# A change to a kernel

A Trainium2 kernel in Tile for eight cores. Each change is traced through the code before it is run; then its result is given, and at the end why.

## The inputs

From the reference program:

~~~python
kernel_name = 'mk_adj_resnorm_d2_adj_r2_6a0649'
~~~

The reference program's inputs, by name, type and shape, before any split over the cores:

~~~text
x: bfloat16 [2048, 256]
adj: bfloat16 [2048, 2048]
L1_gnn_W_sa: bfloat16 [256, 256]
L1_gnn_a_sa: bfloat16 [1, 512]
L1_gnn_W_gcnb: bfloat16 [256, 256]
L1_gnn_b_gcnb: bfloat16 [256]
L1_gnn_Wa: bfloat16 [1, 512]
L1_gnn_ba: bfloat16 [1]
L1_gnn_Wb: bfloat16 [1, 512]
L1_gnn_bb: bfloat16 [1]
~~~

## The kernel

This version passes the check below.

~~~python
from concourse import bass, mybir
from concourse.libnrt import PhysicalAddress, get_dma_mask_from_physical, logical_to_physical_core_id
F32 = mybir.dt.float32
BF16 = mybir.dt.bfloat16
ALU = mybir.AluOpType
ACT = mybir.ActivationFunctionType
ENG = mybir.EngineType
PSUM = bass.MemoryType.PSUM
GROUPS = [list(range(8))]
BIG = 1e30
D = 256
def input_shard_spec():
    return {"adj": (("core_a", "core_b", "hbm"), None)}
def kernel(tc, ins, outs):
    nc = tc.nc
    x, adj = ins["x"], ins["adj"]
    W_sa, a_sa = ins["L1_gnn_W_sa"], ins["L1_gnn_a_sa"]
    W_g, b_g = ins["L1_gnn_W_gcnb"], ins["L1_gnn_b_gcnb"]
    Wa, ba, Wb, bb = ins["L1_gnn_Wa"], ins["L1_gnn_ba"], ins["L1_gnn_Wb"], ins["L1_gnn_bb"]
    out = outs[0]
    V, S, G, T = nc.vector, nc.scalar, nc.gpsimd, nc.tensor
    AX = mybir.AxisListType.X
    with tc.tile_pool(name="c", bufs=1) as cp, tc.tile_pool(name="w", bufs=2) as wp, tc.tile_pool(
        name="ps", bufs=1, space=PSUM
    ) as pp, tc.manual_schedule(engines={ENG.PE, ENG.DVE, ENG.Activation, ENG.SP, ENG.Pool}):
        a0c = [cp.tile([128, 512], BF16, name=f"a0c{c}") for c in range(4)]
        a1h = [cp.tile([128, 1024], BF16, name=f"a1h{c}") for c in range(2)]
        a_nat = [[a[:] for a in a0c], [a1h[c // 2][:, (c % 2) * 512 : (c % 2 + 1) * 512] for c in range(4)]]
        m_nat = [[cp.tile([128, 512], BF16, name=f"m_nat{t}{c}") for c in range(4)] for t in range(2)]
        x_sb = [cp.tile([128, 4, 257], BF16, name=f"x_sb{c}") for c in range(4)]
        x_loc = cp.tile([128, 2, D], BF16, name="x_loc")
        wsa = cp.tile([128, 2, D], BF16, name="wsa")
        wsaT = cp.tile([128, 2, D], BF16, name="wsaT")
        wg = cp.tile([128, 2, 258], BF16, name="wg")
        wr2 = cp.tile([128, 2, 2], BF16, name="wr2")
        bg_row = cp.tile([1, 258], BF16, name="bg_row")
        a_row = cp.tile([1, 512], BF16, name="a_row")
        a_rep = cp.tile([128, 4, 128], BF16, name="a_rep")
        ones_m = cp.tile([128, 128], BF16, name="ones_m")
        ident = cp.tile([128, 128], BF16, name="ident")
        eps = cp.tile([128, 2], F32, name="eps")
        NH = cp.tile([128, 1], F32, name="NH")
        warm = cp.tile([128, 512], BF16, name="warm")
        dummy = cp.tile([128, 1], F32, name="dummy")
        at = cp.tile([128, 16, 256], BF16, name="at")
        nt = cp.tile([128, 16, 256], BF16, name="nt")
        bigm = cp.tile([128, 16, 256], BF16, name="bigm")
        et = cp.tile([128, 16, 256], BF16, name="et")
        x1p = [cp.tile([128, 258], BF16, name=f"x1p{t}") for t in range(2)]
        x1a = [cp.tile([128, 8, 130], BF16, name=f"x1a{t}") for t in range(2)]
        x1b = [cp.tile([128, 8, 128], BF16, name=f"x1b{t}") for t in range(2)]
        x1t = cp.tile([128, 2, 256], BF16, name="x1t")
        sr = [cp.tile([128, 8, 1], F32, name=f"sr{t}") for t in range(2)]
        nsr = [cp.tile([128, 8, 1], F32, name=f"nsr{t}") for t in range(2)]
        wl_rep = cp.tile([128, 2, 128], BF16, name="wl_rep")
        pe = cp.tile([128, 2], F32, name="pe")
        uA = cp.tile([128, 2, 256], BF16, name="uA")
        uE = cp.tile([128, 2, 256], BF16, name="uE")
        o_loc = [cp.tile([128, D], BF16, name=f"o_loc{t}") for t in range(2)]
        og = [cp.tile([128, 8, D], BF16, name=f"og{t}") for t in range(2)]
        V.memset(warm[:], 0.0)
        for c in range(4):
            V.memset(x_sb[c][:, :, 256:257], 1.0)
        V.memset(eps[:], 1e-5)
        V.memset(NH[:], -0.5)
        V.memset(og[1][:], 0.0)
        xv = x.rearrange("(c q p) d -> c p q d", p=128, q=4)
        def load_a0(eng, c):
            eng.dma_start(a_nat[0][c], adj[0:128, c * 512 : (c + 1) * 512])
        def load_a1(eng, c):
            eng.dma_start(a1h[c][:], adj[128:256, c * 1024 : (c + 1) * 1024])
        def load_x(eng, c):
            eng.dma_start(x_sb[c][:, :, 0:256], xv[c])
        load_a0(nc.sync, 0)
        load_a0(S, 2)
        load_a0(nc.sync, 1)
        load_a0(S, 3)
        S.activation(dummy[:], eps[:, 0:1], ACT.Sqrt)
        load_a1(nc.sync, 0)
        load_a1(nc.sync, 1)
        load_x(nc.sync, 0)
        load_x(nc.sync, 1)
        nc.sync.dma_start(wsa[:], W_sa.rearrange("(k p) d -> p k d", p=128))
        load_x(nc.sync, 2)
        load_x(nc.sync, 3)
        pid = nc.sync.partition_id()
        nc.sync.dma_start(x_loc[:], x[bass.ds(pid * 256, 256), :].rearrange("(t p) d -> p t d", t=2))
        G.dma_start(a_row[:], a_sa[:, :])
        G.memset(ident[:], 1.0)
        G.affine_select(
            out=ident[:], in_=ident[:], pattern=[[1, 128]], compare_op=ALU.is_equal, fill=0.0, base=0,
            channel_multiplier=-1,
        )
        G.memset(ones_m[:], 1.0)
        G.memset(og[0][:], 0.0)
        coll = tc.collective(
            replica_groups=GROUPS,
            shared_outs=[x1a[0][:], x1b[0][:], x1a[1][:], x1b[1][:], og[0][:], og[1][:]], sems=5,
        )
        cc = coll.__enter__()
        nc.sync.dma_start(wg[:, :, 0:256], W_g.rearrange("(k p) d -> p k d", p=128))
        with nc.allow_non_contiguous_dma(reason="tiny"):
            for n, W in ((0, Wa), (1, Wb)):
                wv = W.rearrange("o (h k p) -> (o p) h k", p=128, k=2)
                nc.sync.dma_start(wg[:, :, 256 + n], wv[:, 0, :])
                nc.sync.dma_start(wr2[:, :, n], wv[:, 1, :])
            nc.sync.dma_start(bg_row[:, 0:256], b_g.rearrange("(o n) -> o n", o=1))
            nc.sync.dma_start(bg_row[:, 256:257], ba.rearrange("(o n) -> o n", o=1))
            nc.sync.dma_start(bg_row[:, 257:258], bb.rearrange("(o n) -> o n", o=1))
        def bank(name, tag="tr", dt=F32):
            return pp.tile([128, 512], dt, name=name, tag=tag, bufs=5 if tag == "tr" else 1)
        def warmup(n, w):
            for _ in range(n):
                T.matmul(w, warm[:, 0:128], warm[:, 0 : w.shape[-1]], start=True, stop=True, skip_group_check=True)
        trs, trs_at = {}, {}
        def a_tr(t, g, tag="tr", eng=S):
            tr = bank(f"tr{t}{g}", tag)
            trs[t, g] = tr
            for q in range(4):
                T.matmul(
                    tr[:, q * 128 : (q + 1) * 128], a_nat[t][g][:, q * 128 : (q + 1) * 128], ident[:],
                    start=(q == 0), stop=(q == 3), skip_group_check=True,
                )
            js, sl = slice(4 * g, 4 * g + 4), slice(t * 128, (t + 1) * 128)
            trs_at[t, g] = lambda e: (e.copy if e is S else e.tensor_copy)(
                at[:, js, sl], tr[:].rearrange("p (q i) -> p q i", q=4)
            )
            if eng is not None:
                trs_at[t, g](eng)
        def m_tr(t, g, eng):
            tr = trs[t, g]
            for q in range(4):
                T.matmul(
                    tr[:, q * 128 : (q + 1) * 128], m_nat[t][g][:, q * 128 : (q + 1) * 128], dg[t][:],
                    start=False, stop=(q == 3), skip_group_check=True,
                )
            js, sl = slice(4 * g, 4 * g + 4), slice(t * 128, (t + 1) * 128)
            src = tr[:].rearrange("p (q i) -> p q i", q=4)
            if eng is S:
                S.copy(nt[:, js, sl], src)
            else:
                V.tensor_copy(nt[:, js, sl], src)
        def mm1(t, g):
            for q in range(4):
                j = 4 * g + q
                T.matmul(
                    acc[t][:, 0:257], nt[:, j, t * 128 : (t + 1) * 128], x_sb[g][:, q, :],
                    start=(j == 0), stop=(j == 15),
                )
        cn = [cp.tile([128, 4], F32, name=f"cn{t}") for t in range(2)]
        dg = [cp.tile([128, 128], BF16, name=f"dg{t}") for t in range(2)]
        rr = [cp.tile([128, 1], F32, name=f"rr{t}") for t in range(2)]
        def count(t, c):
            V.tensor_scalar(
                out=m_nat[t][c][:], in0=a_nat[t][c], scalar1=0.0, scalar2=0.0, op0=ALU.is_gt, op1=ALU.add,
                accum_out=cn[t][:, c : c + 1],
            )
        def ratio(t):
            cj = wp.tile([128, 4], F32, name="cj")
            cm = wp.tile([128, 1], F32, name="cm")
            V.tensor_scalar(
                out=cj[:], in0=cn[t][:], scalar1=2.5e-25, scalar2=0.0, op0=ALU.max, op1=ALU.add, accum_out=cm[:]
            )
            G.tensor_tensor(out=rr[t][:], in0=cm[:], in1=NH[:], op=ALU.pow)
        def diag(t):
            V.tensor_scalar(out=dg[t][:], in0=ident[:], scalar1=rr[t][:], scalar2=None, op0=ALU.mult)
        def big(t, g, eng=V):
            js, sl = slice(4 * g, 4 * g + 4), slice(t * 128, (t + 1) * 128)
            eng.tensor_scalar(
                out=bigm[:, js, sl], in0=at[:, js, sl], scalar1=0.0, scalar2=BIG, op0=ALU.is_equal, op1=ALU.mult
            )
        def ln1(t, fill=()):
            fill = list(fill)
            w = wp.tile([128, D], F32, name="w")
            deg = acc[t][:, 256:257]
            V.scalar_tensor_tensor(
                out=w[:], in0=x_loc[:, t, :], scalar=deg, in1=acc[t][:, 0:256], op0=ALU.mult, op1=ALU.add
            )
            e2 = wp.tile([128, 1], F32, name="e2")
            V.tensor_scalar(out=e2[:], in0=deg, scalar1=deg, scalar2=1e-5, op0=ALU.mult, op1=ALU.mult)
            st = wp.tile([128, 6], F32, name="st")
            mv = wp.tile([128, 2], F32, name="mv")
            V.bn_stats(out=st[:], in_=w[:])
            if fill:
                fill.pop(0)()
            V.bn_aggr(out=mv[:], in_=st[:])
            sd = wp.tile([128, 1], F32, name="sd")
            S.activation(sd[:], mv[:, 1:2], ACT.Sqrt, bias=e2[:])
            dot = wp.tile([128, 1], F32, name="dot")
            junk = wp.tile([128, D], F32, name="junk")
            V.scalar_tensor_tensor(
                out=junk[:], in0=w[:], scalar=mv[:, 0:1], in1=mi[:, 0:256], op0=ALU.subtract, op1=ALU.mult,
                accum_out=dot[:],
            )
            rs = wp.tile([128, 1], F32, name="rs")
            V.reciprocal(rs[:], sd[:])
            V.tensor_scalar(out=x1p[t][:, 0:1], in0=dot[:], scalar1=rs[:], scalar2=None, op0=ALU.mult)
            V.tensor_scalar(
                out=x1p[t][:, 2:258], in0=w[:], scalar1=mv[:, 0:1], scalar2=rs[:], op0=ALU.subtract, op1=ALU.mult
            )
            V.scalar_tensor_tensor(
                out=x1p[t][:, 1:2], in0=dot[:], scalar=rs[:], in1=x1p[t][:, 0:1], op0=ALU.mult, op1=ALU.subtract
            )
        incs = {}
        def send(s, dst, src):
            incs[s] = incs.get(s, 0) + cc.remote_dma_broadcast_einops(
                dst, src, remote_sem=cc.sems[s], repeat="R p f -> S p R f"
            )
        def left_a(t):
            sl = slice(t * 128, (t + 1) * 128)
            tx = bank("tx", dt=BF16)
            for k in range(2):
                T.transpose(tx[:, k * 128 : (k + 1) * 128], x1p[t][:, 2 + k * 128 : 130 + k * 128], ident[:])
            (S.copy if t == 0 else V.tensor_copy)(x1t[:, :, sl], tx[:, 0:256].rearrange("p (k i) -> p k i", k=2))
        def left_b(t):
            for k in range(2):
                T.matmul(
                    mi[:, 256 + t * 128 : 384 + t * 128], wl_rep[:, k, :], x1t[:, k, t * 128 : (t + 1) * 128],
                    start=(k == 0), stop=(k == 1), skip_group_check=True,
                )
        wps = bank("wps", "acc0")
        warmup(4, wps[:])
        warmup(1, wps[:, 0:128])
        arp = bank("arp", "acc0")
        for g in (0, 2, 1, 3):
            a_tr(0, g)
            count(0, g)
        ratio(0)
        for b in range(4):
            T.matmul(
                arp[:, b * 128 : (b + 1) * 128], a_row[0:1, b * 128 : (b + 1) * 128], ones_m[0:1, :],
                start=(b == 0), stop=(b == 3), skip_group_check=True,
            )
        S.copy(a_rep[:], arp[:].rearrange("p (q i) -> p q i", q=4))
        count(1, 0)
        diag(0)
        big(0, 0, G)
        a_tr(1, 0, eng=None)
        a_tr(1, 1, "mi", eng=None)
        count(1, 1)
        count(1, 2)
        a_tr(1, 2, "acc1", eng=None)
        m_tr(0, 0, S)
        m_tr(0, 1, V)
        m_tr(0, 2, S)
        m_tr(0, 3, S)
        count(1, 3)
        ratio(1)
        big(0, 1, G)
        big(0, 2, G)
        acc = [bank("acc0", "acc0"), None]
        mm1(0, 0)
        a_tr(1, 3, eng=None)
        trs_at[1, 0](V)
        trs_at[1, 1](V)
        trs_at[1, 2](S)
        mm1(0, 1)
        wtp = bank("wtp", "tr", BF16)
        for b in range(2):
            for k in range(2):
                T.transpose(
                    wtp[:, (2 * b + k) * 128 : (2 * b + k + 1) * 128], wsa[:, k, b * 128 : (b + 1) * 128], ident[:]
                )
        trs_at[1, 3](S)
        S.copy(wsaT[:], wtp[:].rearrange("p (b d) -> p b d", b=2))
        mm1(0, 2)
        diag(1)
        m_tr(1, 0, V)
        m_tr(1, 1, S)
        m_tr(1, 2, S)
        mm1(0, 3)
        m_tr(1, 3, S)
        acc[1] = bank("acc1", "acc1")
        mi = bank("mi", "mi")
        for b in range(2):
            T.matmul(mi[:, 0:256], a_rep[:, 2 + b, :], wsaT[:, b, :], start=(b == 0), stop=(b == 1))
        ln1(0, [lambda: big(0, 3)])
        mm1(1, 0)
        mm1(1, 1)
        mm1(1, 2)
        mm1(1, 3)
        send(0, x1a[0][:], x1p[0][:, 0:130])
        send(1, x1b[0][:], x1p[0][:, 130:258])
        left_a(0)
        wlp = bank("wlp")
        for k in range(2):
            for b in range(2):
                T.matmul(
                    wlp[:, k * 128 : (k + 1) * 128], wsaT[:, b, k * 128 : (k + 1) * 128], a_rep[:, b, :],
                    start=(b == 0), stop=(b == 1),
                )
        S.copy(wl_rep[:], wlp[:, 0:256].rearrange("p (k d) -> p k d", k=2))
        UE = [bank("UE0"), bank("UE1")]
        fbs = [bank("fb0"), bank("fb1")]
        for t in range(2):
            T.matmul(fbs[t][:, 0:258], ones_m[0:1, :], bg_row[:], start=True, stop=False, skip_group_check=True)
        left_b(0)
        warmup(2, UE[0][:])
        UA = bank("UA", "acc0")
        def xs(t, r, k):
            return x1a[t][:, r, 2:130] if k == 0 else x1b[t][:, r, :]
        def mma(t, k, r):
            T.matmul(
                UA[:, k * 256 : (k + 1) * 256], xs(t, r, k), at[:, 2 * r + t, :],
                start=(t == 0 and r == 0 and k == 0), stop=(t == 1 and r == 7), skip_group_check=True,
            )
        def mme(t, h, r):
            ev = et[:, 2 * r + t, h * 128 : (h + 1) * 128]
            for k in range(2):
                T.matmul(
                    UE[h][:, k * 128 : (k + 1) * 128], xs(t, r, k), ev,
                    start=(t == 0 and r == 0 and k == 0), stop=(t == 1 and r == 7), skip_group_check=True,
                )
            T.matmul(
                UE[h][:, 256:257], ev, ones_m[:, 0:1], start=False, stop=(t == 1 and r == 7), skip_group_check=True
            )
        def escale(t):
            V.tensor_tensor(out=sr[t][:], in0=x1a[t][:, :, 0:1], in1=x1a[t][:, :, 1:2], op=ALU.add)
            V.tensor_scalar(out=nsr[t][:], in0=sr[t][:], scalar1=-0.01, scalar2=None, op0=ALU.mult)
        def escore(t, r):
            j = 2 * r + t
            sc = wp.tile([128, 256], F32, name="sc", bufs=4)
            V.scalar_tensor_tensor(
                out=sc[:], in0=mi[:, 256:512], scalar=sr[t][:, r, :], in1=bigm[:, j, :], op0=ALU.add, op1=ALU.max
            )
            S.activation(et[:, j, :], sc[:], ACT.Exp, bias=nsr[t][:, r, :], scale=-0.99)
        cc.wait_inc(cc.sems[0], incs[0], acquire=[x1a[0][:]])
        cc.wait_inc(cc.sems[1], incs[1], acquire=[x1b[0][:]])
        for r in range(8):
            mma(0, 0, r)
        ln1(1, [lambda: big(1, 0)])
        S.activation(dummy[:], eps[:, 0:1], ACT.Exp)
        send(2, x1a[1][:], x1p[1][:, 0:130])
        send(2, x1b[1][:], x1p[1][:, 130:258])
        cc.wait_inc(cc.sems[2], incs[2], acquire=[x1a[1][:], x1b[1][:]])
        big(1, 1)
        left_a(1)
        escale(0)
        for r in range(3):
            mma(0, 1, r)
        left_b(1)
        for r in range(3, 8):
            mma(0, 1, r)
        slc = bank("slc", "acc1")
        for t in range(2):
            for k in range(2):
                T.matmul(
                    slc[:, t : t + 1], x1t[:, k, t * 128 : (t + 1) * 128], wl_rep[:, k, 0:1],
                    start=(t == 0 and k == 0), stop=(k == 1), skip_group_check=True,
                )
        S.activation(pe[:], slc[:, 0:2], ACT.Exp, scale=0.01)
        escore(0, 0)
        escore(0, 1)
        big(1, 2)
        escore(0, 2)
        escore(0, 3)
        big(1, 3)
        for r in range(4, 8):
            escore(0, r)
        for t in range(2):
            for k in range(2):
                T.matmul(
                    fbs[t][:, 256:258], x1t[:, k, t * 128 : (t + 1) * 128], wr2[:, k, :], start=False, stop=False,
                    skip_group_check=True,
                )
        for r in range(2):
            for h in range(2):
                mme(0, h, r)
        for k in range(2):
            for r in range(8):
                mma(1, k, r)
        escale(1)
        for r in range(3):
            escore(1, r)
        S.copy(uA[:], UA[:].rearrange("p (k i) -> p k i", k=2))
        for r in range(2, 8):
            for h in range(2):
                mme(0, h, r)
        for r in range(3, 8):
            escore(1, r)
        t1s, sgs = [], []
        for t in range(2):
            sl = slice(t * 128, (t + 1) * 128)
            for k in range(2):
                T.matmul(
                    fbs[t][:, 0:258], uA[:, k, sl], wg[:, k, :], start=False, stop=(k == 1), skip_group_check=True
                )
            th = wp.tile([128, 2], F32, name="th")
            S.activation(th[:], fbs[t][:, 256:258], ACT.Tanh, scale=0.5)
            sg = wp.tile([128, 2], F32, name="sg")
            V.tensor_scalar(out=sg[:], in0=th[:], scalar1=0.5, scalar2=0.5, op0=ALU.mult, op1=ALU.add)
            sgs.append(sg)
        for t in range(2):
            t1 = wp.tile([128, D], F32, name="t1")
            S.activation(t1[:], fbs[t][:, 0:256], ACT.Copy, scale=sgs[t][:, 1:2])
            t1s.append(t1)
        for r in range(4):
            for h in range(2):
                mme(1, h, r)
        for h in range(2):
            for r in range(4, 8):
                mme(1, h, r)
        fas, cas, y2s, mvs, rss = [], [], [None, None], [None, None], [None, None]
        for t in range(2):
            sl = slice(t * 128, (t + 1) * 128)
            S.copy(uE[:, :, sl], UE[t][:, 0:256].rearrange("p (k i) -> p k i", k=2))
            fa = bank("fa", "acc1" if t == 0 else "acc0")
            for k in range(2):
                T.matmul(fa[:, 0:256], uE[:, k, sl], wsa[:, k, :], start=(k == 0), stop=(k == 1))
            fas.append(fa)
        def weight(t):
            den = wp.tile([128, 1], F32, name="den")
            V.scalar_tensor_tensor(
                out=den[:], in0=pe[:, t : t + 1], scalar=1e-5, in1=UE[t][:, 256:257], op0=ALU.mult, op1=ALU.add
            )
            rden = wp.tile([128, 1], F32, name="rden")
            V.reciprocal(rden[:], den[:])
            ca = wp.tile([128, 1], F32, name="ca")
            V.tensor_tensor(out=ca[:], in0=rden[:], in1=sgs[t][:, 0:1], op=ALU.mult)
            cas.append(ca)
        def mix(t):
            t2 = wp.tile([128, D], F32, name="t2")
            V.scalar_tensor_tensor(
                out=t2[:], in0=fas[t][:, 0:256], scalar=cas[t][:], in1=t1s[t][:], op0=ALU.mult, op1=ALU.add
            )
            t3 = wp.tile([128, D], F32, name="t3")
            S.activation(t3[:], t2[:], ACT.Tanh, scale=0.5)
            y2s[t] = t3
        def moments(t):
            y2 = wp.tile([128, D], F32, name="y2")
            V.scalar_tensor_tensor(
                out=y2[:], in0=y2s[t][:], scalar=0.5, in1=x1p[t][:, 2:258], op0=ALU.mult, op1=ALU.add
            )
            y2s[t] = y2
            st = wp.tile([128, 6], F32, name="st2")
            mv = wp.tile([128, 2], F32, name="mv2")
            V.bn_stats(out=st[:], in_=y2[:])
            V.bn_aggr(out=mv[:], in_=st[:])
            mvs[t] = mv
            rs = wp.tile([128, 1], F32, name="rs2")
            rss[t] = rs
            if t == 0:
                v = wp.tile([128, 1], F32, name="v2")
                V.tensor_scalar(out=v[:], in0=mv[:, 1:2], scalar1=1e-5, scalar2=None, op0=ALU.add)
                G.tensor_tensor(out=rs[:], in0=v[:], in1=NH[:], op=ALU.pow)
            else:
                sd = wp.tile([128, 1], F32, name="sd2")
                S.activation(sd[:], mv[:, 1:2], ACT.Sqrt, bias=eps[:, 0:1])
                V.reciprocal(rs[:], sd[:])
        def finish(t):
            V.tensor_scalar(
                out=o_loc[t][:], in0=y2s[t][:], scalar1=mvs[t][:, 0:1], scalar2=rss[t][:], op0=ALU.subtract,
                op1=ALU.mult,
            )
        weight(0)
        mix(0)
        weight(1)
        moments(0)
        mix(1)
        S.activation(dummy[:], eps[:, 0:1], ACT.Sqrt)
        finish(0)
        moments(1)
        finish(1)
        for arm in tc.SwitchCoreId([ENG.Pool]):
            me = arm.logical % 8
            dst = logical_to_physical_core_id(arm.logical - me, arm.node_id_4, trn_type="TRN2")
            pa = PhysicalAddress.from_phys(dst, node_id=arm.node_id_4)
            mask = get_dma_mask_from_physical(arm.pa.phys % 128, dst)
            for t in range(2):
                cc.remote_dma(
                    og[t][:, me, :], o_loc[t][:], remote_sem=cc.sems[3 + t], pid=pa.pnc, routing_id=pa.rid,
                    dma_engine_mask=mask,
                )
            if me == 0:
                total = 0
                for r in range(8):
                    src = logical_to_physical_core_id(arm.logical - me + r, arm.node_id_4, trn_type="TRN2")
                    total += bin(get_dma_mask_from_physical(src, dst)).count("1")
                for t in range(2):
                    cc.wait_inc(cc.sems[3 + t], total, acquire=[og[t][:]])
        coll.__exit__(None, None, None)
        ov = out.rearrange("(r t p) d -> t p r d", p=128, t=2)
        for t in range(2):
            nc.sync.dma_start(ov[t], og[t][:])
~~~

## The check

Each version is built for the chip and then run in the instruction-level simulator with its race detector on. The run must end, and the outputs must be finite and agree with the reference within bounds. A version can fail by a data race, a semaphore race, a deadlock, NaN or inf, wrong values, a read of memory that it has not written, or a refusal by the build. The simulator fills memory that was never written with NaN and refuses most reads of bytes that still belong to an earlier tile. Tile gives a tile its slot at its first write; tiles of one tag take their slots in the order in which the code first writes them, while other ready work may be reordered; a deadlock over slots is found when the kernel is built.

## Change 1, to the kernel above

~~~diff
--- before.py
+++ after.py
@@ -44,7 +44,9 @@
         dummy = cp.tile([128, 1], F32, name="dummy")
         at = cp.tile([128, 16, 256], BF16, name="at")
         nt = cp.tile([128, 16, 256], BF16, name="nt")
-        bigm = cp.tile([128, 16, 256], BF16, name="bigm")
+        edge = cp.tile([128, 16, 256], BF16, name="edge")
+        eraw = cp.tile([128, 4, 2, 256], BF16, name="eraw")
+        sl_sb = cp.tile([128, 256], F32, name="sl_sb")
         et = cp.tile([128, 16, 256], BF16, name="et")
         x1p = [cp.tile([128, 258], BF16, name=f"x1p{t}") for t in range(2)]
         x1a = [cp.tile([128, 8, 130], BF16, name=f"x1a{t}") for t in range(2)]
@@ -52,6 +54,13 @@
         x1t = cp.tile([128, 2, 256], BF16, name="x1t")
         sr = [cp.tile([128, 8, 1], F32, name=f"sr{t}") for t in range(2)]
         nsr = [cp.tile([128, 8, 1], F32, name=f"nsr{t}") for t in range(2)]
+        msr = [cp.tile([128, 8, 1], F32, name=f"msr{t}") for t in range(2)]
+        csr = [cp.tile([128, 8, 1], F32, name=f"csr{t}") for t in range(2)]
+        th = cp.tile([128, 2, 2], F32, name="th")
+        sg = cp.tile([128, 2, 2], F32, name="sg")
+        den = cp.tile([128, 2], F32, name="den")
+        rden = cp.tile([128, 2], F32, name="rden")
+        ca = cp.tile([128, 2], F32, name="ca")
         wl_rep = cp.tile([128, 2, 128], BF16, name="wl_rep")
         pe = cp.tile([128, 2], F32, name="pe")
         uA = cp.tile([128, 2, 256], BF16, name="uA")
@@ -166,9 +175,14 @@
             V.tensor_scalar(out=dg[t][:], in0=ident[:], scalar1=rr[t][:], scalar2=None, op0=ALU.mult)
         def big(t, g, eng=V):
             js, sl = slice(4 * g, 4 * g + 4), slice(t * 128, (t + 1) * 128)
-            eng.tensor_scalar(
-                out=bigm[:, js, sl], in0=at[:, js, sl], scalar1=0.0, scalar2=BIG, op0=ALU.is_equal, op1=ALU.mult
-            )
+            if g < 2:
+                eng.tensor_scalar(
+                    out=edge[:, js, sl], in0=at[:, js, sl], scalar1=0.0, scalar2=None, op0=ALU.not_equal
+                )
+            else:
+                eng.tensor_scalar(
+                    out=edge[:, js, sl], in0=at[:, js, sl], scalar1=0.0, scalar2=BIG, op0=ALU.is_equal, op1=ALU.mult
+                )
         def ln1(t, fill=()):
             fill = list(fill)
             w = wp.tile([128, D], F32, name="w")
@@ -265,11 +279,15 @@
         S.copy(wsaT[:], wtp[:].rearrange("p (b d) -> p b d", b=2))
         mm1(0, 2)
         diag(1)
+        big(1, 0)
+        big(1, 1)
         m_tr(1, 0, V)
+        mm1(0, 3)
         m_tr(1, 1, S)
         m_tr(1, 2, S)
-        mm1(0, 3)
         m_tr(1, 3, S)
+        big(1, 2)
+        big(1, 3)
         acc[1] = bank("acc1", "acc1")
         mi = bank("mi", "mi")
         for b in range(2):
@@ -305,35 +323,50 @@
                 start=(t == 0 and r == 0 and k == 0), stop=(t == 1 and r == 7), skip_group_check=True,
             )
         def mme(t, h, r):
-            ev = et[:, 2 * r + t, h * 128 : (h + 1) * 128]
-            for k in range(2):
-                T.matmul(
-                    UE[h][:, k * 128 : (k + 1) * 128], xs(t, r, k), ev,
-                    start=(t == 0 and r == 0 and k == 0), stop=(t == 1 and r == 7), skip_group_check=True,
-                )
+            for k in range(2):
+                T.matmul(
+                    UE[h][:, k * 128 : (k + 1) * 128], xs(t, r, k), et[:, 2 * r + t, h * 128 : (h + 1) * 128],
+                    start=(t == 0 and r == FIRST and k == 0), stop=False, skip_group_check=True,
+                )
+        def mmr(t, h, r):
             T.matmul(
-                UE[h][:, 256:257], ev, ones_m[:, 0:1], start=False, stop=(t == 1 and r == 7), skip_group_check=True
-            )
+                slc[:, 2 + h : 3 + h], et[:, 2 * r + t, h * 128 : (h + 1) * 128], ones_m[:, 0:1], start=False,
+                stop=False, skip_group_check=True,
+            )
+        FIRST = 4
         def escale(t):
             V.tensor_tensor(out=sr[t][:], in0=x1a[t][:, :, 0:1], in1=x1a[t][:, :, 1:2], op=ALU.add)
+        def escale2(t):
             V.tensor_scalar(out=nsr[t][:], in0=sr[t][:], scalar1=-0.01, scalar2=None, op0=ALU.mult)
+            V.tensor_scalar(out=msr[t][:], in0=sr[t][:], scalar1=-1.0, scalar2=None, op0=ALU.mult)
+            V.tensor_scalar(out=csr[t][:], in0=sr[t][:], scalar1=1.0 / 0.99, scalar2=None, op0=ALU.mult)
         def escore(t, r):
             j = 2 * r + t
             sc = wp.tile([128, 256], F32, name="sc", bufs=4)
             V.scalar_tensor_tensor(
-                out=sc[:], in0=mi[:, 256:512], scalar=sr[t][:, r, :], in1=bigm[:, j, :], op0=ALU.add, op1=ALU.max
+                out=sc[:], in0=mi[:, 256:512], scalar=sr[t][:, r, :], in1=edge[:, j, :], op0=ALU.add, op1=ALU.max
             )
             S.activation(et[:, j, :], sc[:], ACT.Exp, bias=nsr[t][:, r, :], scale=-0.99)
+        def escore2(t, r):
+            sc = wp.tile([128, 2, 256], F32, name="sc2", bufs=2)
+            for q in range(2):
+                V.tensor_scalar(
+                    out=sc[:, q, :], in0=sl_sb[:], scalar1=msr[t][:, r + q, :], scalar2=csr[t][:, r + q, :],
+                    op0=ALU.max, op1=ALU.add,
+                )
+            er = eraw[:, 2 * t + r // 2, :, :]
+            S.activation(er, sc[:], ACT.Exp, scale=-0.99)
+            js = slice(2 * r + t, 2 * r + t + 3, 2)
+            G.tensor_tensor(out=et[:, js, :], in0=er, in1=edge[:, js, :], op=ALU.mult)
         cc.wait_inc(cc.sems[0], incs[0], acquire=[x1a[0][:]])
         cc.wait_inc(cc.sems[1], incs[1], acquire=[x1b[0][:]])
         for r in range(8):
             mma(0, 0, r)
-        ln1(1, [lambda: big(1, 0)])
+        ln1(1)
         S.activation(dummy[:], eps[:, 0:1], ACT.Exp)
         send(2, x1a[1][:], x1p[1][:, 0:130])
         send(2, x1b[1][:], x1p[1][:, 130:258])
         cc.wait_inc(cc.sems[2], incs[2], acquire=[x1a[1][:], x1b[1][:]])
-        big(1, 1)
         left_a(1)
         escale(0)
         for r in range(3):
@@ -341,6 +374,10 @@
         left_b(1)
         for r in range(3, 8):
             mma(0, 1, r)
+        escale2(0)
+        S.copy(sl_sb[:], mi[:, 256:512])
+        for r in range(4, 8):
+            escore(0, r)
         slc = bank("slc", "acc1")
         for t in range(2):
             for k in range(2):
@@ -348,80 +385,74 @@
                     slc[:, t : t + 1], x1t[:, k, t * 128 : (t + 1) * 128], wl_rep[:, k, 0:1],
                     start=(t == 0 and k == 0), stop=(k == 1), skip_group_check=True,
                 )
+        escale(1)
+        escore2(0, 0)
+        escale2(1)
+        escore2(0, 2)
         S.activation(pe[:], slc[:, 0:2], ACT.Exp, scale=0.01)
-        escore(0, 0)
-        escore(0, 1)
-        big(1, 2)
-        escore(0, 2)
-        escore(0, 3)
-        big(1, 3)
-        for r in range(4, 8):
-            escore(0, r)
         for t in range(2):
             for k in range(2):
                 T.matmul(
                     fbs[t][:, 256:258], x1t[:, k, t * 128 : (t + 1) * 128], wr2[:, k, :], start=False, stop=False,
                     skip_group_check=True,
                 )
-        for r in range(2):
+        for r in range(4, 6):
             for h in range(2):
                 mme(0, h, r)
+                mmr(0, h, r)
         for k in range(2):
             for r in range(8):
                 mma(1, k, r)
-        escale(1)
-        for r in range(3):
-            escore(1, r)
+        escore2(1, 0)
         S.copy(uA[:], UA[:].rearrange("p (k i) -> p k i", k=2))
-        for r in range(2, 8):
+        escore2(1, 2)
+        for r in (6, 7, 0, 1, 2, 3):
             for h in range(2):
                 mme(0, h, r)
-        for r in range(3, 8):
-            escore(1, r)
-        t1s, sgs = [], []
+                mmr(0, h, r)
+        escore(1, 4)
+        escore(1, 5)
+        t1s = []
         for t in range(2):
             sl = slice(t * 128, (t + 1) * 128)
             for k in range(2):
                 T.matmul(
                     fbs[t][:, 0:258], uA[:, k, sl], wg[:, k, :], start=False, stop=(k == 1), skip_group_check=True
                 )
-            th = wp.tile([128, 2], F32, name="th")
-            S.activation(th[:], fbs[t][:, 256:258], ACT.Tanh, scale=0.5)
-            sg = wp.tile([128, 2], F32, name="sg")
-            V.tensor_scalar(out=sg[:], in0=th[:], scalar1=0.5, scalar2=0.5, op0=ALU.mult, op1=ALU.add)
-            sgs.append(sg)
+            S.activation(th[:, t, :], fbs[t][:, 256:258], ACT.Tanh, scale=0.5)
+        escore(1, 6)
+        escore(1, 7)
+        V.tensor_scalar(out=sg[:], in0=th[:], scalar1=0.5, scalar2=0.5, op0=ALU.mult, op1=ALU.add)
         for t in range(2):
             t1 = wp.tile([128, D], F32, name="t1")
-            S.activation(t1[:], fbs[t][:, 0:256], ACT.Copy, scale=sgs[t][:, 1:2])
+            V.tensor_scalar(out=t1[:], in0=fbs[t][:, 0:256], scalar1=sg[:, t, 1:2], scalar2=None, op0=ALU.mult)
             t1s.append(t1)
-        for r in range(4):
+        for r in range(6):
             for h in range(2):
                 mme(1, h, r)
-        for h in range(2):
-            for r in range(4, 8):
-                mme(1, h, r)
-        fas, cas, y2s, mvs, rss = [], [], [None, None], [None, None], [None, None]
+                mmr(1, h, r)
+        mme(1, 0, 6)
+        for r in (6, 7):
+            for h in range(2):
+                mmr(1, h, r)
+        mme(1, 0, 7)
+        mme(1, 1, 6)
+        mme(1, 1, 7)
+        fas, y2s, mvs, rss = [], [None, None], [None, None], [None, None]
         for t in range(2):
             sl = slice(t * 128, (t + 1) * 128)
             S.copy(uE[:, :, sl], UE[t][:, 0:256].rearrange("p (k i) -> p k i", k=2))
-            fa = bank("fa", "acc1" if t == 0 else "acc0")
+            fa = bank("fa")
             for k in range(2):
                 T.matmul(fa[:, 0:256], uE[:, k, sl], wsa[:, k, :], start=(k == 0), stop=(k == 1))
             fas.append(fa)
-        def weight(t):
-            den = wp.tile([128, 1], F32, name="den")
-            V.scalar_tensor_tensor(
-                out=den[:], in0=pe[:, t : t + 1], scalar=1e-5, in1=UE[t][:, 256:257], op0=ALU.mult, op1=ALU.add
-            )
-            rden = wp.tile([128, 1], F32, name="rden")
-            V.reciprocal(rden[:], den[:])
-            ca = wp.tile([128, 1], F32, name="ca")
-            V.tensor_tensor(out=ca[:], in0=rden[:], in1=sgs[t][:, 0:1], op=ALU.mult)
-            cas.append(ca)
+        V.scalar_tensor_tensor(out=den[:], in0=pe[:], scalar=1e-5, in1=slc[:, 2:4], op0=ALU.mult, op1=ALU.add)
+        V.reciprocal(rden[:], den[:])
+        V.tensor_tensor(out=ca[:], in0=rden[:], in1=sg[:, :, 0], op=ALU.mult)
         def mix(t):
             t2 = wp.tile([128, D], F32, name="t2")
             V.scalar_tensor_tensor(
-                out=t2[:], in0=fas[t][:, 0:256], scalar=cas[t][:], in1=t1s[t][:], op0=ALU.mult, op1=ALU.add
+                out=t2[:], in0=fas[t][:, 0:256], scalar=ca[:, t : t + 1], in1=t1s[t][:], op0=ALU.mult, op1=ALU.add
             )
             t3 = wp.tile([128, D], F32, name="t3")
             S.activation(t3[:], t2[:], ACT.Tanh, scale=0.5)
@@ -452,9 +483,7 @@
                 out=o_loc[t][:], in0=y2s[t][:], scalar1=mvs[t][:, 0:1], scalar2=rss[t][:], op0=ALU.subtract,
                 op1=ALU.mult,
             )
-        weight(0)
         mix(0)
-        weight(1)
         moments(0)
         mix(1)
         S.activation(dummy[:], eps[:, 0:1], ACT.Sqrt)
~~~

### Trace

1. Hunks in order.
   - `edge` replaces `bigm`; `eraw` [128,4,2,256] and `sl_sb` are new.
   - `msr`, `csr`, `th`, `sg`, `den`, `rden`, `ca` become pool-`c` tiles.
   - `big` writes a 0/1 mask for g<2 and the 0/BIG form for g≥2.
   - `big(1,0..3)` moves ahead of `acc[1]`; `mm1(0, 3)` moves ahead of `m_tr(1, 1, S)`.
   - `mme` loses its row sum and gets `FIRST = 4` and `stop=False`; `mmr` puts the row sum in `slc[:, 2 + h]` (tag acc1).
   - `escale` splits; `escore2` is new, with tag sc2 (bufs=2) and a Pool multiply.
   - `ln1(1)` loses its fill. The score calls are reordered. `t1` moves to Vector. `fa` moves to tag tr. `weight` becomes three joint operations.

2. Does every reader of `edge` get the form it expects? `escore` uses j=2r+t with r=4..7, so j=8..15, groups 2 and 3, the BIG form. `escore2(t, 0)` and `escore2(t, 2)` cover r=0..3, j=0..7, groups 0 and 1, the mask. Writers: `big(0,0..2,G)`, `big(0, 3)` as the fill of `ln1(0)`, and `big(1,0..3)` on Vector. That is both halves of all four groups, all before the first score. `escore` is never called with r<4 now.

3. Is `at` written before the moved `big(1, g)`? `trs_at[1, 0](V)`, `trs_at[1, 1](V)`, `trs_at[1, 2](S)` and `trs_at[1, 3](S)` are all traced above `diag(1)`. `big(1, 2)` on Vector waits for Scalar copies, which by data wait only for `a_tr` on TensorE. `mm1(0, 3)` needs `nt` from `m_tr(0, 3, S)`, traced long before. No cycle.

4. Is the algebra of `escore2` the same? The old form is exp(-0.99·max(sl+sr,0) − 0.01·sr). The new one is max(sl,−sr)+sr/0.99 = relu(sl+sr) − sr + sr/0.99 = relu + sr·0.01/0.99. Times −0.99 this gives −0.99·relu − 0.01·sr, which agrees. The mask then multiplies by 0 or 1, where the old exponent of −1e30 gave 0. Unmasked exponents are at most −0.01·sr, which is small here, so no inf times 0.

5. Indices of `escore2`.
   - t=0,r=0: `eraw` row 0, js=0:3:2, so j=0,2.
   - t=0,r=2: row 1, j=4,6.
   - t=1,r=0: row 2, j=1,3.
   - t=1,r=2: row 3, js=5:8:2, so j=5,7.
   - `er`, `sc` and the `et` slice are all [128,2,256]. The two `tensor_scalar` trips fill q=0 and q=1 fully before the Exp. Together with r=4..7 all 16 rows of `et` are written.

6. Operands. `msr` and `csr` are two [128,1] fp32 scalars, the same dtype, as the Trainium skill's VectorE page requires. The Pool multiply and Pool `not_equal` touch only SBUF, so Pool's lack of a PSUM port is respected. `t1` has one PSUM tensor input and an SBUF scalar; `den` has one PSUM input, `slc[:, 2:4]`. `ca` multiplies [128,2] by `sg[:, :, 0]`, also [128,2].

7. New tiles before their reads. `sl_sb` copies `mi[:, 256:512]`, written by `left_b(0)` and `left_b(1)`, both above. `nsr`, `msr` and `csr` for t=0 come from `escale2(0)`, before `escore(0, 4)`; for t=1 from `escale2(1)`, before `escore2(1, 0)`. `escale(1)` reads `x1a[1]` after the `wait_inc` on sems[2] that acquires it. `th` gets both t before `sg`.

8. Could the Scalar copy of `mi` collide with Vector reads of `mi` in `escore(0, 4)`? Same bank, two engines. Tile orders same-bank pairs of two engines within one tensor, so Vector waits for the copy. Scalar reaches that copy once `left_b(1)` is done, and that depends on nothing later in Vector's stream.

9. `slc` is now written by TensorE after Scalar's read. `S.activation(pe[:], slc[:, 0:2], ...)` is traced before the first `mmr(0, 0, 4)`, so that matmul waits for `pe`. Scalar reaches `pe` after exp(0,4..7) and the two `escore2` exps, none of which needs a later matmul. TensorE only stalls.

10. Do the written-bits of `slc` survive? The only start is t=0,k=0 of the score matmuls, issued before any `mmr`. Per the PSUM page this clears the bits of the whole 2 KiB bank over the quadrants written; the output covers 128 partitions. The first `mmr` into column 2 or 3 finds the bit clear and overwrites, so stale `acc1` data is not added; later ones accumulate. No later start hits this bank, because `fa` left tag acc1.

11. `UE[h]`: first issued is `mme(0, 0, 4)`, k=0, with `r == FIRST`, so it starts and clears; k=1 overwrites its own columns. The same holds for h=1. Warm-up data in UE0 is thereby discarded. Trips for t=0: r=4,5,6,7,0,1,2,3. For t=1: r=0..5 for both h, then (0,6),(0,7),(1,6),(1,7). `mmr` for t=1 covers 0..5, then 6,7. Each pair occurs once. Nothing sets stop on UE; the PSUM page says `last_mm` has no observable effect, and `skip_group_check=True` is on these calls.

12. Slots of tag tr (5): first writes run ..., tx, wlp, fb0, fb1, UE0, tx (second), UE1, fa, fa. With fb0, fb1, UE0 and UE1 held, the fifth slot passes from tx to the first `fa`. The second `fa` needs a release: fb0 after its `t1` on Vector, or UE0 after its `uE` copy. Both are traced earlier and neither waits for `fa`. Could `t1` be stuck? It needs `sg`, then `th`, then the `fbs` matmuls, which precede the last `mme` on TensorE. No cycle. The total remains 5+3 = 8 banks.

13. Scores across queues: the third `sc2` tile waits for exp of (0,0), the fifth `sc` for exp(0,4); both are earlier on Scalar. Scalar's `uA` copy waits for `mma(1, ...)`, behind `mme(0, ·, 4..5)`, whose `et` rows come from earlier exps. `escore2(1, 2)` then follows. TensorE's `mme(0, h, 0)` needs Pool's product of (0,0), whose exp precedes `pe`. Pool takes its four products after the sends and before its `pow` in `moments(0)`. Every wait points backwards in the trace.

14. Leftovers: `sgs`, `cas`, `weight` and `bigm` have no remaining use. `FIRST` and `slc` are bound before the first call that reads them. `t1` uses both of its two slots, with both readers in `mix`. SBUF growth is about 9 KiB, well below the limit given tiles of 8 KiB and less.

15. Weighing. No fault was found. The riskiest new access is the row sum sharing the `slc` bank with the `pe` read; it closes on the single start at `t == 0 and k == 0`, issued before `mmr`, plus the same-bank ordering of `pe` before `mmr`. The residue is the groups never stopped when `fa`, without the skip flag, may take a UE bank; the printed lines show nothing that refuses it. The forecast is a pass.

Verdict before the run: it passes the check (chance of passing: 82 in 100).

### Result

The version was refused by the build.

~~~text
AssertionError: tensor_scalar on nc.gpsimd: op0=not_equal and op1=bypass must each be one of bypass, add, subtract, mult, max, min, is_equal, is_gt, is_ge, is_le, is_lt, the Pool engine's TENSOR_SCALAR op set (neuron-cc: NCC_IXCG966 "Instruction engine check failed (Pool)"; a bit-vector op pair is a Vector-engine-only form there, NCC_IBIR766). not_equal and the bit-vector ops run on nc.vector.tensor_scalar; divide, pow, mod and abs_max on neither engine's tensor_scalar
~~~

## Trying a fix

The message refuses a `tensor_scalar` on `nc.gpsimd` with `op0=not_equal` and `op1=bypass`: `not_equal` is not in Pool's op set. The new branch `if g < 2` in `big` writes the 0/1 mask with `op0=ALU.not_equal, scalar2=None`. The unchanged calls `big(0, 0, G)` and `big(0, 1, G)` send that form to Pool; the first one traced is refused. `big(0, 2, G)` takes the other branch, `is_equal` then `mult`, which Pool has. A repair that keeps this mask on Pool must supply it with ops from Pool's list. Comparing with 0.0 twice does so: a zero gives 1 and then 0, any other value gives 0 and then 1. Mending `big` covers both Pool calls and keeps the engine placement; `is_gt` would also build, but it rests on the sign of `adj`.

~~~diff
--- before.py
+++ after.py
@@ -178,5 +178,5 @@
             if g < 2:
                 eng.tensor_scalar(
-                    out=edge[:, js, sl], in0=at[:, js, sl], scalar1=0.0, scalar2=None, op0=ALU.not_equal
+                    out=edge[:, js, sl], in0=at[:, js, sl], scalar1=0.0, scalar2=0.0, op0=ALU.is_equal, op1=ALU.is_equal
                 )
             else:
~~~

Both ops are in the list that the message prints, and the mask is exact for either sign, so the refusal should go. No tile, slot or wait is added. The refusal came early in the build and may have hidden a later fault: the Pool `mult` into a strided slice of `et`, the `UE` and `slc` groups left with `stop=False`, or the second `fa` taking a released bank. The slot order and algebra recount cleanly, so a pass is more likely than not. Chance of passing: 80 in 100.

The patched version passed the check.

The run confirms that the refusal is gone and that nothing else in the change fails this check; the patched version was not run on a chip. The patch cures the fault for the check. It adds no wait, keeps the mask, the split of groups and each engine, and gives up no part of the change. `big(1, 0)` and `big(1, 1)` on Vector now use the double comparison too, though `not_equal` was allowed there.

## Why change 1 failed

The rule comes from the message: each operation of a `tensor_scalar` must belong to the set of the engine that issues it, and Pool's set is narrower than Vector's. Memory access is a separate test. Before the change, `big` had a single form, `op0=ALU.is_equal` with `op1=ALU.mult`, both in Pool's set, so any group could be given to `G`.

On a chip. The build refuses this version, so no program exists and nothing reaches a chip.

The trace in hindsight. Step 6 went wrong: "The Pool multiply and Pool `not_equal` touch only SBUF". It tested only the memory of the operation and assumed that the operation itself was legal on Pool. The code showed that `op0` had changed in a helper with an `eng` parameter, and step 2 had listed `big(0,0..2,G)` beside the mask form. Whether Pool has the operation should have stayed open as an unproved point.

Step 15 ranked the row sum in the `slc` bank as the riskiest access and passed over the new operation. The patched version passed with that row sum, the `UE` groups without a stop and the second `fa` unchanged.

Step 12's slot order holds: `warmup(2, UE[0][:])` writes UE0 before `left_a(1)` writes the second `tx`, and `mme` first writes UE1 after it. Its total of 8 banks stands. Step 11's "Nothing sets stop on UE" overlooks `warmup(2, UE[0][:])`, whose matmuls have `stop=True`; only the `mme` calls set none, and the refusal does not turn on it. Step 5's account of `eraw` rows and `js` holds.

To carry over. When a change alters the ALU operation in a helper that takes its engine as an argument, list every caller's engine and check the new operation against that engine's own `tensor_scalar` set; Pool's lacks `not_equal`, while Vector has it.
